# A change to a kernel

A Trainium2 kernel in raw Bass for eight cores. Each change is traced through the code before it is run; then its result is given, and at the end why.

## The inputs

From the reference program:

~~~python
kernel_name = 'mk_dlrm_tower_d1_rec_r8_bd1ec0'
~~~

The reference program's inputs, by name, type and shape, before any split over the cores:

~~~text
dense_ctx: float32 [512, 16]
ids: int32 [512, 39]
tbl_0: float32 [125000, 16]
tbl_1: float32 [1000, 16]
tbl_2: float32 [125000, 16]
tbl_3: float32 [12500, 16]
tbl_4: float32 [12500, 16]
tbl_5: float32 [1250, 16]
tbl_6: float32 [1000, 16]
tbl_7: float32 [1000, 16]
tbl_8: float32 [12500, 16]
tbl_9: float32 [1250, 16]
tbl_10: float32 [125000, 16]
tbl_11: float32 [1250, 16]
tbl_12: float32 [125000, 16]
tbl_13: float32 [1250, 16]
tbl_14: float32 [1250, 16]
tbl_15: float32 [1000, 16]
tbl_16: float32 [125000, 16]
tbl_17: float32 [12500, 16]
tbl_18: float32 [12500, 16]
tbl_19: float32 [125000, 16]
tbl_20: float32 [1000, 16]
tbl_21: float32 [125000, 16]
tbl_22: float32 [1250, 16]
tbl_23: float32 [1250, 16]
tbl_24: float32 [1250, 16]
tbl_25: float32 [125000, 16]
tbl_26: float32 [125000, 16]
tbl_27: float32 [12500, 16]
tbl_28: float32 [1000, 16]
tbl_29: float32 [1000, 16]
tbl_30: float32 [1250, 16]
tbl_31: float32 [125000, 16]
tbl_32: float32 [1250, 16]
tbl_33: float32 [1000, 16]
tbl_34: float32 [1250, 16]
tbl_35: float32 [12500, 16]
tbl_36: float32 [1000, 16]
tbl_37: float32 [12500, 16]
tbl_38: float32 [12500, 16]
W_top1: float32 [272, 512]
b_top1: float32 [512]
W_top2: float32 [512, 256]
b_top2: float32 [256]
W_top3: float32 [256, 1]
L0_rec_w0: float32 [39, 39, 128]
L0_rec_w1: float32 [39, 64, 128]
L0_rec_w2: float32 [39, 64, 128]
L0_rec_b0: float32 [128]
L0_rec_b1: float32 [128]
L0_rec_b2: float32 [128]
~~~

## The kernel

This version passes the check below. Lines that stand in the diff are not repeated here, as marked.

~~~python
from collections import namedtuple
from contextlib import ExitStack
import numpy as np
import concourse.bass as bass
from concourse import mybir
F32 = mybir.dt.float32
F32R = mybir.dt.float32r
I32 = mybir.dt.int32
ALU = mybir.AluOpType
ACT = mybir.ActivationFunctionType
AX_X = mybir.AxisListType.X
CORES = 8
BATCH = 512
ROWS = BATCH // CORES
FIELDS = 39
DIM = 16
MAPS = 128
HALF = MAPS // 2
DENSE = 16
HID1, HID2 = 512, 256
P = 128
CHUNK_ROWS = 16
CHUNKS = ROWS // CHUNK_ROWS
COLS = CHUNK_ROWS * DIM
# ... lines 25 to 38 stand in the diff
UNITS = L12_TILES // UNIT
L0_UNIT = 2
L0_UNITS = -(-L0_TILES // L0_UNIT)
LAST = UNITS - 1
LOWS = {
    (0, 0): "WWWW", (0, 1): "WWWW", (0, 2): "PPPP", (0, 3): "PPPP",
    (1, 0): "WVVVV", (1, 1): "WVVPV", (1, 2): "WPPPP", (1, 3): "WPPPP",
    (2, 0): "WPPPP", (2, 1): "WPPPP", (2, 2): "WPPPP", (2, 3): "WPPPV",
}
SPLIT_TILES = list(range(UNIT, UNIT * LAST)) + [PAIRED_TILE]
WHOLE_TILES = list(range(UNIT)) + list(range(UNIT * LAST, PAIRED_TILE))
STORED_TILES = SPLIT_TILES + WHOLE_TILES
Unit = namedtuple("Unit", "layer chunk g tiles low")
def unit(layer, chunk, g):
    size, n = (L0_UNIT, L0_TILES) if layer == 0 else (UNIT, L12_TILES)
    return Unit(layer, chunk, g, list(range(size * g, min(size * (g + 1), n))), LOWS[layer, chunk][g])
SEQUENCE = ("00:0 00:1 00:2 00:3 10:0 10:1 10:2 10:3 01:0 01:1 10:4 01:2 01:3 "
            "11:0 02:0 20:0 02:1 11:1 02:2 20:1 02:3 11:2 20:2 11:3 20:3 11:4 20:4 "
            "12:0 03:0 21:0 03:1 12:1 03:2 21:1 03:3 12:2 21:2 12:3 21:3 12:4 21:4 "
            "13:0 13:1 22:0 13:2 13:3 22:1 13:4 22:2 22:3 22:4 "
            "23:0 23:1 23:2 23:3 23:4")
ORDER = [unit(int(s[0]), int(s[1]), int(s[3])) for s in SEQUENCE.split()]
PLACE = {(u.layer, u.chunk, u.g): i for i, u in enumerate(ORDER)}
assert len(PLACE) == len(ORDER) == CHUNKS * (L0_UNITS + 2 * UNITS)
SPLITS = [i for i, u in enumerate(ORDER) if u.low != "W"]
PAIRS = [i for i, u in enumerate(ORDER) if u.layer > 0 and u.g == LAST]
# ... lines 65 to 70 stand in the diff
Z_BANKS = 4
STAGES = sorted(Z_BANK, key=lambda s: PLACE[s[0], s[1], 0])
def reads_of(layer):
# ... lines 74 to 88 stand in the diff
W1_SPLIT_BEFORE = PLACE[1, 0, 0]
W2_SPLIT_BEFORE = PLACE[0, 1, 0]
W0_SPLIT_BEFORE = PLACE[1, 1, 0]
TOWER_BEFORE = PLACE[2, 3, 3]
B_LAYERS, B_TOP1 = 0, 3
# ... lines 94 to 100 stand in the diff
            return ctx.enter_context(nc.sbuf_tensor(name, shape, dt))
        def bank(name):
# ... lines 103 to 113 stand in the diff
        w_whole = {k: sb(f"w{k}_whole", [P, len(WHOLE_TILES), MAPS]) for k in (1, 2)}
        w_hi = {k: sb(f"w{k}_hi", [P, len(SPLIT_TILES), MAPS], F32R) for k in (1, 2)}
        w_lo = {k: sb(f"w{k}_lo", [P, len(SPLIT_TILES), MAPS], F32R) for k in (1, 2)}
# ... lines 117 to 122 stand in the diff
        lows = sb("lows", [P, PART_SLOTS, UNIT, COLS], F32R)
        pair_parts = sb("pair_parts", [P, PAIR_SLOTS, COLS], F32R)
        direct2 = sb("direct2", [P, 2, COLS])
        feats = sb("feats", [P, 2, ROWS])
        y_sb = sb("y_sb", [1, ROWS])
        direct01 = x_rep
        def room(chunk, tile, rows, inner, count):
            tiles = -(-inner * count // COLS)
# ... lines 131 to 160 stand in the diff
        tower_in = sem("tower_in")
        rows_known = sem("rows_known")
        gathers_done = [sem(f"gathers_done{c}") for c in range(CHUNKS)]
        last_gathers_done = [sem(f"last_gathers_done{c}") for c in range(CHUNKS)]
        w0_added = sem("w0_added")
        w_hi_ready = {k: sem(f"w{k}_hi_ready") for k in range(3)}
        w_lo_ready = {k: sem(f"w{k}_lo_ready") for k in range(3)}
        x_stored = [sem(f"x_stored{c}") for c in range(CHUNKS)]
# ... lines 169 to 177 stand in the diff
        units_used = sem("units_used")
        xk_ready = [sem(f"xk_ready{c}") for c in range(CHUNKS)]
        z_out = [sem(f"z_out{b}") for b in range(Z_BANKS)]
        direct01_out = [sem(f"direct01_out{c}") for c in range(CHUNKS)]
        direct2_out = sem("direct2_out")
        direct01_summed = sem("direct01_summed")
        direct2_summed = sem("direct2_summed")
        tower_mm = sem("tower_mm")
        hid_ready = {"act": sem("hid_ready_act"), "dve": sem("hid_ready_dve")}
        y_ready = sem("y_ready")
        stored = sem("stored")
        block = ctx.enter_context(nc.Block())
        def first_of(loads, g):
            return max(g0 for g0, _ in loads if g0 <= g)
        def rows_of(i):
            return R0 if ORDER[i].layer == 0 else P
        def his_until(i):
            return SPLITS.index(i) + 1
        def lows_until(i):
            return sum(ORDER[j].low == ORDER[i].low for j in SPLITS if j <= i)
        def product_of(i):
            return products[0:rows_of(i), i % PRODUCT_SLOTS, 0:len(ORDER[i].tiles), :]
        def part_of(parts, i):
            return parts[0:rows_of(i), FULL_SPLITS.index(i) % PART_SLOTS, 0:len(ORDER[i].tiles), :]
        def paired(i):
# ... lines 203 to 208 stand in the diff
                u, lo = products[HALF:P, i % PRODUCT_SLOTS, UNIT - 1, :], hi
            else:
                u, hi, lo = product_of(i), part_of(highs, i), part_of(lows, i)
            return engine.tensor_tensor(lo, u, hi.bitcast(F32), ALU.subtract)
# ... lines 213 to 234 stand in the diff
                sp.dma_start(x_spread[:, c, PAIRED_TILE, :],
                             x_rows[c, FIELDS - 1, :].partition_broadcast(P)).then_inc(x_last_in[c], 16)
            def fill(c):
                sp.wait_ge(x_seeded[c], 2 * 16)
                for q0, q1 in FILLS[c]:
                    t0, t1 = q0 * UNIT, min(q1 * UNIT, PAIRED_TILE)
                    for a in range(1, SEED):
                        sp.dma_start(x_spread[a:P:SEED, c, t0:t1, :], x_spread[0:P:SEED, c, t0:t1, :]
# ... lines 243 to 278 stand in the diff
            sp.dma_start(wt1_sb, w_top1[0:2 * P, :].rearrange("(a p) m -> p a m", p=P)).then_inc(tower_in, 16)
            sp.dma_start(wt1d_sb, w_top1[2 * P:2 * P + DENSE, :]).then_inc(tower_in, 16)
            sp.dma_start(wt2_sb, w_top2.rearrange("(a p) m -> p a m", p=P)).then_inc(tower_in, 16)
            sp.dma_start(dense_sb[:, :], dense_t).then_inc(tower_in, 16)
            sp.wait_ge(y_ready, 1)
            sp.dma_start(out, y_sb[:, :]).then_inc(stored, 16)
            sp.wait_ge(stored, 16)
        @block.gpsimd
        def _(pool):
            pool.wait_ge(rows_known, 1)
            for c in range(CHUNKS):
                for i in range(SLOTS):
                    n, done = (P, gathers_done[c]) if i < SLOTS - 1 else (LAST_ROWS, last_gathers_done[c])
                    nc.gpsimd.indirect_dma_start(
                        out=gathered[0:n, c, i, :], out_offset=None, in_=tables,
                        in_offset=bass.IndirectOffsetOnAxis(
                            ap=rows_sb[0:n, c * SLOTS + i:c * SLOTS + i + 1], axis=0),
                    ).then_inc(done, 16)
            for i in SPLITS:
                if ORDER[i].low == "P":
                    pool.wait_ge(his_made, his_until(i))
                    if paired(i):
                        for c in range(CHUNKS):
                            pool.wait_ge(gathers_done[c], 16 * (SLOTS - 1))
                            pool.wait_ge(last_gathers_done[c], 16)
                    if lows_until(i) > 1:
                        pool.wait_ge(low_made["P"], lows_until(i) - 1)
                    low_part(nc.gpsimd, i).then_inc(low_made["P"], 1)
        @block.scalar
        def _(act):
            def store_x(c):
                def store(row, i0, i1, n):
                    rows = x_dram[c, row * CHUNK_ROWS:row * CHUNK_ROWS + (i1 - i0) * n, :]
                    act.dma_start(rows.rearrange("(i p) d -> p i d", p=n), gathered[0:n, c, i0:i1, :]
# ... lines 313 to 339 stand in the diff
                        act.wait_ge(direct2_summed, c - 1)
                    nc.scalar.activation(direct2[:, c % 2, :], zc, ACT.Relu, bias=small_sb[:, 2:3]).then_inc(read, 1)
# ... lines 342 to 368 stand in the diff
                    act.wait_ge(w0_added, 1)
                    nc.scalar.activation(w0_hi[:, :, :], w0_sb[:, :, :], ACT.Copy).then_inc(w_hi_ready[0], 1)
                if u.low != "W":
                    high_part(i)
                for layer, c in outs.get(i, ()):
                    stage_out(layer, c)
            for k in range(0, len(HIDDEN), 2):
                hidden, hid_bank, bias = HIDDEN[k]
                act.wait_ge(tower_mm, k + 1)
                nc.scalar.activation(hidden, hid_bank, ACT.Relu, bias=bias).then_inc(hid_ready["act"], 1)
            act.wait_ge(tower_mm, HID1 // P + HID2 // P + 1)
# ... lines 380 to 385 stand in the diff
                                        ALU.subtract).then_inc(w_lo_ready[k], 1)
            def multiply(i):
                layer, c, g, tiles, _ = ORDER[i]
# ... lines 389 to 411 stand in the diff
                dve.wait_ge(his_made, his_until(i))
                low_part(nc.vector, i).then_inc(low_made["V"], 1)
            def sum01(c):
                for layer in range(2):
                    dve.wait_ge(z_out[Z_BANK[layer, c]], reads_before((layer, c)) + 3)
                nc.vector.tensor_reduce(feats[:, 0, c * CHUNK_ROWS:(c + 1) * CHUNK_ROWS],
                                        direct01[:, c, :].rearrange("p (b d) -> p b d", d=DIM), AX_X, ALU.add
                                        ).then_inc(direct01_summed, 1)
            def sum2(c):
                dve.wait_ge(z_out[Z_BANK[2, c]], reads_before((2, c)) + 1)
# ... lines 422 to 439 stand in the diff
                    split_low(2, w_raw[2], w_lo[2], w_hi[2])
                if i == W0_SPLIT_BEFORE:
                    split_low(0, w0_sb[:, :, :], w0_lo, w0_hi)
                multiply(i)
                while waiting and waiting[0] <= i - LOW_AFTER:
                    lower(waiting.pop(0))
                if u.low == "V":
                    waiting.append(i)
                for summed, c in sums.get(i, ()):
                    summed(c)
            for i in waiting:
                lower(i)
            sum2(CHUNKS - 1)
            for k in range(1, len(HIDDEN), 2):
                hidden, hid_bank, bias = HIDDEN[k]
                dve.wait_ge(tower_mm, k + 1)
# ... lines 456 to 466 stand in the diff
                    pe.wait_ge(products_made, i + 1)
                    for k, t in enumerate(tiles):
# ... lines 469 to 475 stand in the diff
                        s = t if layer == 0 else SPLIT_TILES.index(t)
                        hi, lo = (w0_hi, w0_lo) if layer == 0 else (w_hi[layer], w_lo[layer])
# ... lines 478 to 500 stand in the diff
                    pe.wait_ge(w_whole_in[u.layer], 16)
                if u.layer > 0 and u.chunk == 0 and u.g == 1:
                    pe.wait_ge(w_lo_ready[u.layer], 1)
                if i == TOWER_BEFORE:
                    pe.wait_ge(tower_in, 4 * 16)
# ... lines 506 to 517 stand in the diff
            for a in range(HID1 // P):
                pe.wait_ge(hid_ready["act" if a % 2 == 0 else "dve"], a // 2 + 1)
                for m in range(HID2 // P):
                    mm = nc.tensor.matmul(hid2_banks[m], wt2_sb[:, a, m * P:(m + 1) * P], hid1[:, a, :],
                                          start=(a == 0), stop=(a == HID1 // P - 1))
                    if a == HID1 // P - 1:
                        mm.then_inc(tower_mm, 1)
            for m in range(HID2 // P):
                k = HID1 // P + m
                pe.wait_ge(hid_ready["act" if k % 2 == 0 else "dve"], k // 2 + 1)
                mm = nc.tensor.matmul(y_bank[0:1, :], small_sb[:, W_TOP3 + m:W_TOP3 + m + 1], hid2[:, m, :],
                                      start=(m == 0), stop=(m == HID2 // P - 1))
            mm.then_inc(tower_mm, 1)
def kernel(**inputs):
    import concourse.bacc as bacc
    from concourse.bass_utils import run_bass_kernel_spmd
    def arr(name):
        return np.ascontiguousarray(inputs[name])
    tables = [arr(f"tbl_{f}") for f in range(FIELDS)]
    starts = np.cumsum([0] + [t.shape[0] for t in tables[:-1]]).astype(np.int32)
    ids = arr("ids").astype(np.int32)
    padded = np.zeros((CORES, CHUNKS, CHUNK_ROWS, SLOTS * SLOT_FIELDS), np.int32)
    padded[..., :FIELDS] = ids.reshape(CORES, CHUNKS, CHUNK_ROWS, FIELDS)
    ids_laid = padded.reshape(CORES, CHUNKS, CHUNK_ROWS, SLOTS, SLOT_FIELDS).transpose(0, 4, 2, 1, 3).reshape(
        CORES, P, CHUNKS * SLOTS)
    bases = np.zeros(SLOTS * SLOT_FIELDS, np.int32)
    bases[:FIELDS] = starts
# ... lines 545 to 571 stand in the diff
        "w_top2": arr("W_top2"),
    }
    dense = arr("dense_ctx").reshape(CORES, ROWS, DENSE)
    feeds = [dict(shared,
# ... lines 576 to 582 stand in the diff
    interaction_tower(nc, *args)
    r = run_bass_kernel_spmd(nc, [{f"in_{k}": feed[k] for k in names} for feed in feeds],
                             core_ids=list(range(CORES)))
    return np.concatenate([r.results[core]["out_y"].reshape(ROWS, 1) for core in range(CORES)], axis=0)
~~~

## The check

Each version is built for the chip and then run in the instruction-level simulator with its race detector on. The run must end, and the outputs must be finite and agree with the reference within bounds. A version can fail by a data race, a semaphore race, a deadlock, NaN or inf, wrong values, a read of memory that it has not written, or a refusal by the build. The simulator fills memory that was never written with NaN and refuses most reads of bytes that still belong to an earlier tile. The race detector takes semaphore waits and drains, with what follows from them, as order. Queue order serves between TensorE's matmuls and transposes, except in the row-tile case below; on another engine it does not order a compute instruction's write after an earlier compute instruction's read, whatever the distance. It also counts as data races, when nothing orders them, two engines on one PSUM bank and 32-partition quadrant, reads included; two matmuls from different row tiles of one tiling mode into one bank and quadrant; and two Pool instructions in which different Q7 cores both read or both write the same 16 partitions, the cores being counted from each operand's start partition. A wait on an engine's compute instruction covers its earlier compute instructions. Most reads of SBUF or PSUM bytes last written under another tensor's name are refused, padding included.

## Change 1, to the kernel above

~~~diff
--- before.py
+++ after.py
@@ -25,14 +25,13 @@
 SLOT_FIELDS = P // CHUNK_ROWS
 SLOTS = -(-FIELDS // SLOT_FIELDS)
 LAST_ROWS = (FIELDS - SLOT_FIELDS * (SLOTS - 1)) * CHUNK_ROWS
-AGAIN_SLOTS = 3
-CIRCLE = FIELDS + AGAIN_SLOTS * SLOT_FIELDS
 REP = 3
-STEP = P // REP
-R0 = REP * STEP
+R0 = REP * FIELDS
 SHIFTS = (FIELDS + 1) // 2
 L0_TILES = -(-SHIFTS // REP)
-assert REP * L0_TILES - 1 + STEP <= CIRCLE
+CIRCLE = R0 + REP * (L0_TILES - 1)
+LOW_ROW = P // 2
+HL = LOW_ROW + FIELDS
 L12_TILES = -(-FIELDS // 2)
 PAIRED_TILE = L12_TILES - 1
 UNIT = 4
@@ -65,6 +64,17 @@
 FULL_SPLITS = [i for i in SPLITS if i not in PAIRS]
 STAGE_END = {(layer, c): max(PLACE[u.layer, u.chunk, u.g] for u in ORDER if (u.layer, u.chunk) == (layer, c))
              for layer in range(3) for c in range(CHUNKS)}
+SECOND_AFTER, USED = [], {}
+waiting = []
+for i, u in enumerate(ORDER):
+    late = list(waiting)
+    waiting = [i] if u.low != "W" else []
+    if waiting and STAGE_END[u.layer, u.chunk] == i:
+        late, waiting = late + waiting, []
+    SECOND_AFTER.append(late)
+    for j in ([i] if u.low == "W" else []) + late:
+        USED[j] = len(USED) + 1
+assert not waiting
 L0_ORDER = [i for i, u in enumerate(ORDER) if u.layer == 0]
 Z_BANK = {(0, 0): 0, (1, 0): 1, (0, 1): 2, (1, 1): 3, (0, 2): 0, (2, 0): 1, (1, 2): 0, (0, 3): 2, (2, 1): 1,
           (1, 3): 2, (2, 2): 3, (2, 3): 1}
@@ -74,15 +84,16 @@
     return 1 if layer == 2 else 3
 def reads_before(stage):
     return sum(reads_of(s[0]) for s in STAGES[:STAGES.index(stage)] if Z_BANK[s] == Z_BANK[stage])
-L0_LOADS = [[(0, 1), (1, L0_UNITS)]] + 3 * [[(0, L0_UNITS)]]
-FILLS = [[(1, 3), (3, UNITS)]] + 3 * [[(0, 2), (2, UNITS)]]
+DIRECT = 2
+FILLS = [[(2, 3), (3, UNITS)]] + 3 * [[(0, 2), (2, UNITS)]]
 SEED = 4
 PRODUCT_SLOTS = 6
 PART_SLOTS = 5
 PAIR_SLOTS = 2
 LOW_AFTER = 1
-STORE_BEFORE = {1: PLACE[0, 0, 3], 2: PLACE[0, 0, 3], 3: PLACE[1, 0, 3]}
+STORE_BEFORE = {1: PLACE[0, 0, 0], 2: PLACE[1, 0, 1], 3: PLACE[1, 0, 3]}
 COPY_BEFORE = {1: PLACE[0, 1, 0], 2: PLACE[0, 2, 0], 3: PLACE[0, 3, 0]}
+SHIFT_BEFORE = {(c, g): PLACE[0, c, max(g - 1, 0)] for c in range(1, CHUNKS) for g in range(L0_UNITS)}
 OUT_LAG = {(0, 0): 0, (1, 0): 1, (0, 1): 0, (1, 1): 2, (0, 2): 1, (2, 0): 2, (1, 2): 2, (0, 3): 1, (2, 1): 2,
            (1, 3): 2, (2, 2): 2, (2, 3): 0}
 W1_HIGH_BEFORE = PLACE[0, 0, 3]
@@ -94,7 +105,8 @@
 B_TOP2 = B_TOP1 + HID1 // P
 W_TOP3 = B_TOP2 + HID2 // P
 SMALL = W_TOP3 + HID2 // P
-def interaction_tower(nc, tables, ids_bases, small, w0_parts, w1, w2, dense_t, w_top1, w_top2, out):
+CONSTS = CIRCLE + SMALL
+def interaction_tower(nc, tables, ids_bases, consts, w0_parts, w1, w2, dense_t, w_top1, w_top2, out):
     ctx = ExitStack()
     with ctx:
         def sb(name, shape, dt=F32):
@@ -103,11 +115,12 @@
             return ctx.enter_context(nc.psum_tensor(name, [P, 2, COLS], F32))
         def sem(name):
             return ctx.enter_context(nc.semaphore(name))
-        x_dram = nc.dram_tensor("x_dram", (CHUNKS, CIRCLE * CHUNK_ROWS, DIM), F32, kind="Internal").ap()
+        x_dram = nc.dram_tensor("x_dram", (CHUNKS, FIELDS * CHUNK_ROWS, DIM), F32, kind="Internal").ap()
         x_rows = x_dram.rearrange("c (f b) d -> c f (b d)", b=CHUNK_ROWS)
         ids_sb = sb("ids_sb", [P, 2, CHUNKS * SLOTS], I32)
         rows_sb = sb("rows_sb", [P, CHUNKS * SLOTS], I32)
-        small_sb = sb("small_sb", [P, SMALL])
+        consts_sb = sb("consts_sb", [P, CONSTS])
+        circle_r = sb("circle_r", [HL, CIRCLE], F32R)
         w0_sb = sb("w0_sb", [R0, L0_TILES, MAPS])
         w0_hi = sb("w0_hi", [R0, L0_TILES, MAPS], F32R)
         w0_lo = sb("w0_lo", [R0, L0_TILES, MAPS], F32R)
@@ -117,6 +130,8 @@
         dense_sb = sb("dense_sb", [DENSE, ROWS])
         gathered = sb("gathered", [P, CHUNKS, SLOTS, DIM])
         x_rep = sb("x_rep", [P, CHUNKS, COLS])
+        x_twice = sb("x_twice", [HL, CHUNKS, COLS])
+        x_hl = sb("x_hl", [HL, CHUNKS, COLS], F32R)
         x_spread = sb("x_spread", [P, CHUNKS, L12_TILES, COLS])
         products = sb("products", [P, PRODUCT_SLOTS, UNIT, COLS])
         highs = sb("highs", [P, PART_SLOTS, UNIT, COLS], F32R)
@@ -131,30 +146,29 @@
             return x_spread[0:rows, chunk, tile:tile + tiles, :].rearrange("p a n -> p (a n)")[
                 :, 0:inner * count].rearrange("p (j s) -> p j s", s=inner)
         w_raw = {1: room(2, 0, P, MAPS, len(SPLIT_TILES)), 2: room(2, 7, P, MAPS, len(SPLIT_TILES))}
-        w0_raw = room(3, 0, R0, MAPS, 2 * L0_TILES)
-        SHIFT_HOME = {0: 7, 1: 0, 2: 7}
-        shifted = [x_spread[:, 3, SHIFT_HOME[c]:SHIFT_HOME[c] + L0_TILES, :] for c in range(3)]
-        shifted.append(sb("shifted3", [P, L0_TILES, COLS])[:, :, :])
+        w0_raw = room(3, 0, P, MAPS, 2 * L0_TILES)
         wt1_sb = room(0, 0, P, HID1, 2)
         wt1d_sb = room(0, 4, DENSE, HID1, 1)[:, 0, :]
         wt2_sb = room(0, 6, P, HID2, HID1 // P)
-        xk = [bank(f"xk{c}") for c in range(CHUNKS)]
+        circle_raw = consts_sb[0:HL, 0:CIRCLE]
+        small_sb = consts_sb[:, CIRCLE:CONSTS]
+        xk_banks = [bank(f"xk{i}") for i in range(2)]
         z_banks = [bank(f"z{i}") for i in range(Z_BANKS)]
-        xk_of = [b[:, 0, :] for b in xk]
-        x_of = [b[:, 1, :] for b in xk]
+        shift_banks = [bank(f"shifted{i}") for i in range(2)]
+        xk = [xk_banks[c % 2][:, c // 2, :] for c in range(CHUNKS)]
         z = {s: z_banks[b][:, 0, :] for s, b in Z_BANK.items()}
         tower_z = sorted((b for b in range(Z_BANKS) if b != Z_BANK[2, CHUNKS - 1]),
                          key=lambda b: max(STAGE_END[s] for s in STAGES if Z_BANK[s] == b))
-        hid1_banks = [b[:, 0, 0:ROWS] for b in xk[0:3]] + [z_banks[tower_z[0]][:, 0, 0:ROWS]]
+        hid1_banks = [b[:, 0, 0:ROWS] for b in (shift_banks[0], shift_banks[1], xk_banks[0], z_banks[tower_z[0]])]
         hid2_banks = [z_banks[b][:, 0, 0:ROWS] for b in tower_z[1:]]
-        y_bank = xk[0][:, 1, 0:ROWS]
+        y_bank = shift_banks[0][:, 1, 0:ROWS]
         hid1 = products[:, 0, 0:2, :].rearrange("p a n -> p (a n)")[:, 0:HID1 // P * ROWS].rearrange(
             "p (m b) -> p m b", b=ROWS)
         hid2 = products[:, 0, 2, 0:HID2 // P * ROWS].rearrange("p (m b) -> p m b", b=ROWS)
         HIDDEN = ([(hid1[:, m, :], hid1_banks[m], small_sb[:, B_TOP1 + m:B_TOP1 + m + 1]) for m in range(HID1 // P)]
                   + [(hid2[:, m, :], hid2_banks[m], small_sb[:, B_TOP2 + m:B_TOP2 + m + 1]) for m in range(HID2 // P)])
         ids_in = sem("ids_in")
-        small_in = sem("small_in")
+        consts_in = sem("consts_in")
         w0_in = sem("w0_in")
         w_split_in = {k: sem(f"w{k}_split_in") for k in (1, 2)}
         w_whole_in = {k: sem(f"w{k}_whole_in") for k in (1, 2)}
@@ -169,9 +183,13 @@
         x_spread_in = [[sem(f"x_spread_in{c}_{q}") for q in range(UNITS)] for c in range(CHUNKS)]
         x_seeded = [sem(f"x_seeded{c}") for c in range(CHUNKS)]
         x_last_in = [sem(f"x_last_in{c}") for c in range(CHUNKS)]
-        x_rep_ready = [sem(f"x_rep_ready{c}") for c in range(CHUNKS)]
+        circle_ready = sem("circle_ready")
+        x_cleared = sem("x_cleared")
+        x_twice_in = [sem(f"x_twice_in{c}") for c in range(CHUNKS)]
+        x_hi_made = sem("x_hi_made")
+        x_lo_made = sem("x_lo_made")
+        shift_made = sem("shift_made")
         x_rep_in = [sem(f"x_rep_in{c}") for c in range(CHUNKS)]
-        shifted_in = [[sem(f"shifted_in{c}_{g}") for g in range(L0_UNITS)] for c in range(CHUNKS)]
         products_made = sem("products_made")
         his_made = sem("his_made")
         low_made = {"V": sem("vector_lows"), "P": sem("pool_lows")}
@@ -203,6 +221,8 @@
             return i in PAIRS
         def pair_part(i):
             return pair_parts[:, PAIRS.index(i) % PAIR_SLOTS, :]
+        def shift_bank(c, g):
+            return shift_banks[(L0_UNITS * c + g) % 2]
         def low_part(engine, i):
             if paired(i):
                 hi = pair_part(i)[HALF:P, :]
@@ -213,22 +233,18 @@
         @block.sync
         def _(sp):
             sp.dma_start(ids_sb[:, :, :], ids_bases).then_inc(ids_in, 16)
+            sp.dma_start(consts_sb[:, :], consts).then_inc(consts_in, 16)
             sp.dma_start(w0_raw, w0_parts).then_inc(w0_in, 16)
-            sp.dma_start(small_sb[:, :], small).then_inc(small_in, 16)
             n = len(SPLIT_TILES)
             sp.dma_start(w_whole[1][:, :, :], w1[:, n:, :]).then_inc(w_whole_in[1], 16)
-            def load_rep(c):
-                rows = bass.AP(x_dram.tensor, c * CIRCLE * COLS, [[COLS, STEP], [0, REP], [1, COLS]])
+            def load_x(c):
+                for row in (0, LOW_ROW):
+                    sp.dma_start(x_twice[row:row + FIELDS, c, :], x_rows[c, :, :]).then_inc(x_twice_in[c], 16)
+                rows = bass.AP(x_dram.tensor, c * FIELDS * COLS, [[COLS, FIELDS], [0, REP], [1, COLS]])
                 sp.dma_start(x_rep[0:R0, c, :], rows).then_inc(x_rep_in[c], 16)
-            def load_shifted(c, g0, g1):
-                t0, t1 = g0 * L0_UNIT, min(g1 * L0_UNIT, L0_TILES)
-                rows = bass.AP(x_dram.tensor, (c * CIRCLE + t0) * COLS,
-                               [[COLS, STEP], [L0_TILES * COLS, REP], [1, (t1 - t0) * COLS]])
-                sp.dma_start(shifted[c][0:R0, t0:t1, :].rearrange("p t n -> p (t n)"), rows
-                             ).then_inc(shifted_in[c][g0], 16)
             def seed(c, t0):
                 for i in range(2):
-                    rows = bass.AP(x_dram.tensor, (c * CIRCLE + i * PAIRED_TILE + t0) * COLS,
+                    rows = bass.AP(x_dram.tensor, (c * FIELDS + i * PAIRED_TILE + t0) * COLS,
                                    [[0, HALF // SEED], [1, (PAIRED_TILE - t0) * COLS]])
                     sp.dma_start(x_spread[i * HALF:(i + 1) * HALF:SEED, c, t0:PAIRED_TILE, :].rearrange(
                         "p t n -> p (t n)"), rows).then_inc(x_seeded[c], 16)
@@ -243,36 +259,33 @@
                                      ).then_inc(x_spread_in[c][q0], 16)
             sp.wait_ge(gathers_done[0], 16 * (SLOTS - 1))
             sp.dma_start(w_raw[1], w1[:, 0:n, :]).then_inc(w_split_in[1], 16)
-            sp.wait_ge(x_stored[0], 3 * 16)
-            load_rep(0)
-            for g0, g1 in L0_LOADS[0]:
-                load_shifted(0, g0, g1)
-            for i in range(2):
-                rows = bass.AP(x_dram.tensor, i * PAIRED_TILE * COLS, [[0, HALF], [1, UNIT * COLS]])
-                sp.dma_start(x_spread[i * HALF:(i + 1) * HALF, 0, 0:UNIT, :].rearrange("p t n -> p (t n)"), rows
-                             ).then_inc(x_spread_in[0][0], 16)
-            seed(0, UNIT)
+            sp.wait_ge(x_cleared, 1)
+            sp.wait_ge(x_stored[0], 2 * 16)
+            load_x(0)
+            for g in range(DIRECT):
+                t0 = g * UNIT
+                for i in range(2):
+                    rows = bass.AP(x_dram.tensor, (i * PAIRED_TILE + t0) * COLS, [[0, HALF], [1, UNIT * COLS]])
+                    sp.dma_start(x_spread[i * HALF:(i + 1) * HALF, 0, t0:t0 + UNIT, :].rearrange("p t n -> p (t n)"),
+                                 rows).then_inc(x_spread_in[0][g], 16)
+                if g == 0:
+                    seed(0, DIRECT * UNIT)
             sp.dma_start(w_whole[2][:, :, :], w2[:, n:, :]).then_inc(w_whole_in[2], 16)
             fill(0)
-            sp.wait_ge(w0_added, 1)
-            sp.wait_ge(x_stored[1], 3 * 16)
-            load_rep(1)
-            load_shifted(1, 0, L0_UNITS)
+            sp.wait_ge(x_stored[1], 2 * 16)
+            load_x(1)
             sp.dma_start(w_raw[2], w2[:, 0:n, :]).then_inc(w_split_in[2], 16)
             seed(1, 0)
-            sp.wait_ge(products_made, STAGE_END[0, 0] + 1)
-            sp.wait_ge(x_stored[2], 3 * 16)
-            load_rep(2)
+            sp.wait_ge(x_stored[2], 2 * 16)
+            load_x(2)
             fill(1)
-            load_shifted(2, 0, L0_UNITS)
             sp.wait_ge(w_lo_ready[1], 1)
             sp.wait_ge(w_lo_ready[2], 1)
             seed(2, 0)
-            sp.wait_ge(x_stored[3], 3 * 16)
-            load_rep(3)
-            load_shifted(3, 0, L0_UNITS)
+            sp.wait_ge(x_stored[3], 2 * 16)
+            load_x(3)
             fill(2)
-            sp.wait_ge(products_made, max(STAGE_END[0, 1], STAGE_END[0, 2]) + 1)
+            sp.wait_ge(w0_added, 1)
             seed(3, 0)
             fill(3)
             sp.wait_ge(products_made, STAGE_END[2, 0] + 1)
@@ -313,27 +326,26 @@
                                   ).then_inc(x_stored[c], 16)
                 act.wait_ge(gathers_done[c], 16 * (SLOTS - 1))
                 store(0, 0, SLOTS - 1, P)
-                store(FIELDS, 0, AGAIN_SLOTS, P)
                 act.wait_ge(last_gathers_done[c], 16)
                 store(SLOT_FIELDS * (SLOTS - 1), SLOTS - 1, SLOTS, LAST_ROWS)
-            def copy_x(c):
-                act.wait_ge(x_rep_in[c], 16)
-                nc.scalar.activation(x_of[c][0:R0, :], x_rep[0:R0, c, :], ACT.Copy).then_inc(x_rep_ready[c], 1)
+            def split_x_high(c):
+                act.wait_ge(x_twice_in[c], 2 * 16)
+                nc.scalar.activation(x_hl[:, c, :], x_twice[:, c, :], ACT.Copy).then_inc(x_hi_made, 1)
             def high_part(i):
                 act.wait_ge(products_made, i + 1)
                 if paired(i):
                     n = PAIRS.index(i)
                     if n >= PAIR_SLOTS:
-                        act.wait_ge(units_used, PAIRS[n - PAIR_SLOTS] + 1)
+                        act.wait_ge(units_used, USED[PAIRS[n - PAIR_SLOTS]])
                     src, dst = products[:, i % PRODUCT_SLOTS, UNIT - 1, :], pair_part(i)
                 else:
                     n = FULL_SPLITS.index(i)
                     if n >= PART_SLOTS:
-                        act.wait_ge(units_used, FULL_SPLITS[n - PART_SLOTS] + 1)
+                        act.wait_ge(units_used, USED[FULL_SPLITS[n - PART_SLOTS]])
                     src, dst = product_of(i), part_of(highs, i)
                 nc.scalar.activation(dst, src, ACT.Copy).then_inc(his_made, 1)
             def stage_out(layer, c):
-                act.wait_ge(units_used, STAGE_END[layer, c] + 1)
+                act.wait_ge(units_used, USED[STAGE_END[layer, c]])
                 zc, read = z[layer, c], z_out[Z_BANK[layer, c]]
                 if layer == 2:
                     if c >= 2:
@@ -342,27 +354,28 @@
                     return
                 bias = small_sb[0:HALF, layer:layer + 1]
                 for half in (slice(0, HALF), slice(HALF, P)):
-                    nc.scalar.activation(xk_of[c][half, :], zc[0:HALF, :], ACT.Relu, bias=bias).then_inc(read, 1)
+                    nc.scalar.activation(xk[c][half, :], zc[0:HALF, :], ACT.Relu, bias=bias).then_inc(read, 1)
                 nc.scalar.activation(direct01[layer * HALF:(layer + 1) * HALF, c, :], zc[HALF:P, :], ACT.Relu,
                                      bias=small_sb[HALF:P, layer:layer + 1]).then_inc(read, 1)
             def split_high(k, raw, whole_in):
                 act.wait_ge(whole_in, 16)
                 nc.scalar.activation(w_hi[k][:, :, :], raw, ACT.Copy).then_inc(w_hi_ready[k], 1)
-            act.wait_ge(small_in, 16)
+            act.wait_ge(consts_in, 16)
+            nc.scalar.activation(circle_r[:, :], circle_raw, ACT.Copy).then_inc(circle_ready, 1)
             store_x(0)
-            copy_x(0)
+            split_x_high(0)
             outs = {}
             for stage, lag in OUT_LAG.items():
                 outs.setdefault(STAGE_END[stage] + lag, []).append(stage)
             for i, u in enumerate(ORDER):
+                if i == W1_HIGH_BEFORE:
+                    split_high(1, w_raw[1], w_split_in[1])
                 for c, at in STORE_BEFORE.items():
                     if at == i:
                         store_x(c)
                 for c, at in COPY_BEFORE.items():
                     if at == i:
-                        copy_x(c)
-                if i == W1_HIGH_BEFORE:
-                    split_high(1, w_raw[1], w_split_in[1])
+                        split_x_high(c)
                 if i == W2_SPLIT_BEFORE:
                     split_high(2, w_raw[2], w_split_in[2])
                 if i == W0_SPLIT_BEFORE:
@@ -380,6 +393,11 @@
             nc.scalar.activation(y_sb[:, :], y_bank[0:1, :], ACT.Copy).then_inc(y_ready, 1)
         @block.vector
         def _(dve):
+            def split_x_low(c):
+                dve.wait_ge(x_hi_made, c + 1)
+                hi = x_hl[LOW_ROW:HL, c, :]
+                nc.vector.tensor_tensor(hi, x_twice[LOW_ROW:HL, c, :], hi.bitcast(F32),
+                                        ALU.subtract).then_inc(x_lo_made, 1)
             def split_low(k, raw, lo, hi):
                 dve.wait_ge(w_hi_ready[k], 1)
                 nc.vector.tensor_tensor(lo[:, :, :], raw, hi[:, :, :].bitcast(F32),
@@ -389,23 +407,23 @@
                 if i >= PRODUCT_SLOTS:
                     before = i - PRODUCT_SLOTS
                     if ORDER[before].low == "W" or paired(before):
-                        dve.wait_ge(units_used, before + 1)
+                        dve.wait_ge(units_used, USED[before])
                     else:
                         dve.wait_ge(low_made[ORDER[before].low], lows_until(before))
                 n = rows_of(i)
                 if layer == 0:
-                    dve.wait_ge(x_rep_ready[c], 1)
-                    dve.wait_ge(shifted_in[c][first_of(L0_LOADS[c], g)], 16)
-                    spread, x = shifted[c][0:n, tiles[0]:tiles[0] + len(tiles), :], x_of[c][0:n, :]
+                    dve.wait_ge(x_rep_in[c], 16)
+                    dve.wait_ge(shift_made, L0_UNITS * c + g + 1)
+                    spread, x = shift_bank(c, g)[0:n, 0:len(tiles), :], x_rep[0:n, c, :]
                 else:
-                    if (c, g) == (0, 0):
-                        dve.wait_ge(x_spread_in[0][0], 2 * 16)
+                    if c == 0 and g < DIRECT:
+                        dve.wait_ge(x_spread_in[0][g], 2 * 16)
                     else:
                         dve.wait_ge(x_spread_in[c][first_of(FILLS[c], g)], 16 * (SEED - 1))
                     if g == LAST:
                         dve.wait_ge(x_last_in[c], 16)
                     dve.wait_ge(z_out[Z_BANK[layer - 1, c]], reads_before((layer - 1, c)) + 2)
-                    spread, x = x_spread[:, c, tiles[0]:tiles[0] + len(tiles), :], xk_of[c]
+                    spread, x = x_spread[:, c, tiles[0]:tiles[0] + len(tiles), :], xk[c]
                 nc.vector.tensor_tensor(product_of(i), spread, x.unsqueeze(1).to_broadcast([n, len(tiles), COLS]),
                                         ALU.mult).then_inc(products_made, 1)
             def lower(i):
@@ -422,18 +440,23 @@
                 nc.vector.tensor_reduce(feats[:, 1, c * CHUNK_ROWS:(c + 1) * CHUNK_ROWS],
                                         direct2[:, c % 2, :].rearrange("p (b d) -> p b d", d=DIM), AX_X, ALU.add
                                         ).then_inc(direct2_summed, 1)
+            nc.vector.memset(x_twice[32:LOW_ROW, :, :], 0.0).then_inc(x_cleared, 1)
             dve.wait_ge(ids_in, 16)
             nc.vector.tensor_tensor(rows_sb[:, :], ids_sb[:, 0, :], ids_sb[:, 1, :], ALU.add).then_inc(rows_known, 1)
             dve.wait_ge(w0_in, 16)
             dve.wait_ge(last_gathers_done[0], 16)
-            nc.vector.tensor_tensor(w0_sb[:, :, :], w0_raw[:, 0:L0_TILES, :], w0_raw[:, L0_TILES:, :],
+            nc.vector.tensor_tensor(w0_sb[:, :, :], w0_raw[0:R0, 0:L0_TILES, :], w0_raw[0:R0, L0_TILES:, :],
                                     ALU.add).then_inc(w0_added, 1)
+            split_x_low(0)
             sums = {}
             for (layer, c), lag in OUT_LAG.items():
                 if layer > 0 and (layer, c) != (2, CHUNKS - 1):
                     sums.setdefault(STAGE_END[layer, c] + lag + 2, []).append((sum01 if layer == 1 else sum2, c))
             waiting = []
             for i, u in enumerate(ORDER):
+                for c, at in COPY_BEFORE.items():
+                    if at == i:
+                        split_x_low(c)
                 if i == W1_SPLIT_BEFORE:
                     split_low(1, w_raw[1], w_lo[1], w_hi[1])
                 if i == W2_SPLIT_BEFORE:
@@ -456,11 +479,20 @@
                 nc.vector.tensor_scalar(hidden, hid_bank, bias, 0.0, ALU.add, ALU.max).then_inc(hid_ready["dve"], 1)
         @block.tensor
         def _(pe):
-            def accumulate(i):
+            def shift_x(c, g):
+                pe.wait_ge(x_lo_made, c + 1)
+                use = L0_UNITS * c + g
+                if use >= 2:
+                    pe.wait_ge(products_made, PLACE[0, (use - 2) // L0_UNITS, (use - 2) % L0_UNITS] + 1)
+                for k, t in enumerate(ORDER[PLACE[0, c, g]].tiles):
+                    last = nc.tensor.matmul(shift_bank(c, g)[0:R0, k, :], circle_r[:, REP * t:REP * t + R0],
+                                            x_hl[:, c, :], start=True, stop=True)
+                last.then_inc(shift_made, 1)
+            def first_pass(i):
                 layer, c, g, tiles, low = ORDER[i]
                 zc = z[layer, c]
                 n = rows_of(i)
-                end = L0_TILES - 1 if layer == 0 else L12_TILES - 1
+                end = L0_TILES - 1
                 if g == 0 and reads_before((layer, c)):
                     pe.wait_ge(z_out[Z_BANK[layer, c]], reads_before((layer, c)))
                 if low == "W" or paired(i):
@@ -469,7 +501,10 @@
                         if layer > 0 and t == PAIRED_TILE:
                             continue
                         w = w0_sb[0:n, t, :] if layer == 0 else w_whole[layer][:, WHOLE_TILES.index(t), :]
-                        last = nc.tensor.matmul(zc, w, product_of(i)[:, k, :], start=(t == 0), stop=(t == end))
+                        last = nc.tensor.matmul(zc, w, product_of(i)[:, k, :], start=(t == 0),
+                                                stop=(layer == 0 and t == end))
+                    if low == "W":
+                        last.then_inc(units_used, 1)
                 else:
                     pe.wait_ge(his_made, his_until(i))
                     for k, t in enumerate(tiles):
@@ -478,23 +513,36 @@
                         high = part_of(highs, i)[:, k, :]
                         nc.tensor.matmul(zc, hi[0:n, s, :], high, start=(t == 0), stop=False)
                         nc.tensor.matmul(zc, lo[0:n, s, :], high, start=False, stop=False)
+            def second_pass(i):
+                layer, c, g, tiles, low = ORDER[i]
+                zc = z[layer, c]
+                n = rows_of(i)
+                if paired(i):
+                    s = SPLIT_TILES.index(PAIRED_TILE)
+                    pe.wait_ge(low_made[low], lows_until(i))
+                    nc.tensor.matmul(zc, w_lo[layer][0:HALF, s, :], pair_part(i)[0:HALF, :], start=False, stop=False)
+                    last = nc.tensor.matmul(zc, w_hi[layer][:, s, :], pair_part(i), start=False, stop=True)
+                else:
                     pe.wait_ge(low_made[low], lows_until(i))
                     for k, t in enumerate(tiles):
                         s = t if layer == 0 else SPLIT_TILES.index(t)
                         hi = w0_hi if layer == 0 else w_hi[layer]
                         last = nc.tensor.matmul(zc, hi[0:n, s, :], part_of(lows, i)[:, k, :], start=False,
-                                                stop=(t == end))
-                if paired(i):
-                    s = SPLIT_TILES.index(PAIRED_TILE)
-                    pe.wait_ge(low_made[low], lows_until(i))
-                    nc.tensor.matmul(zc, w_lo[layer][0:HALF, s, :], pair_part(i)[0:HALF, :], start=False, stop=False)
-                    last = nc.tensor.matmul(zc, w_hi[layer][:, s, :], pair_part(i), start=False, stop=True)
+                                                stop=(layer == 0 and t == L0_TILES - 1))
                 last.then_inc(units_used, 1)
             def tower1(m, half, **ends):
                 return nc.tensor.matmul(hid1_banks[m], wt1_sb[:, half, m * P:(m + 1) * P], feats[:, half, :], **ends)
+            pe.wait_ge(circle_ready, 1)
+            shift_x(0, 0)
+            shift_x(0, 1)
             for i, u in enumerate(ORDER):
+                for (c, g), at in SHIFT_BEFORE.items():
+                    if at == i:
+                        shift_x(c, g)
                 if i == 0:
                     pe.wait_ge(w0_added, 1)
+                if u.layer == 0 and u.chunk == 0 and u.g + 2 < L0_UNITS:
+                    shift_x(0, u.g + 2)
                 if u.low != "W" and u.layer == 0:
                     pe.wait_ge(w_lo_ready[0], 1)
                 if u.layer > 0 and u.chunk == 0 and u.g == 0:
@@ -506,12 +554,14 @@
                     pe.wait_ge(direct01_summed, CHUNKS)
                     pe.wait_ge(products_made, STAGE_END[2, 2] + 1)
                     pe.wait_ge(z_out[tower_z[0]], sum(reads_of(s[0]) for s in STAGES if Z_BANK[s] == tower_z[0]))
-                    pe.wait_ge(small_in, 16)
+                    pe.wait_ge(products_made, STAGE_END[0, 3] + 1)
                     for m in range(HID1 // P):
                         nc.tensor.matmul(hid1_banks[m], wt1d_sb[:, m * P:(m + 1) * P], dense_sb[:, :],
                                          start=True, stop=False)
                         tower1(m, 0, start=False, stop=False)
-                accumulate(i)
+                first_pass(i)
+                for j in SECOND_AFTER[i]:
+                    second_pass(j)
             pe.wait_ge(direct2_summed, CHUNKS)
             for m in range(HID1 // P):
                 tower1(m, 1, start=False, stop=True).then_inc(tower_mm, 1)
@@ -545,27 +595,31 @@
     bases = np.tile(np.repeat(bases.reshape(SLOTS, SLOT_FIELDS).T, CHUNK_ROWS, axis=0), CHUNKS)
     f = np.arange(FIELDS)
     w0 = arr("L0_rec_w0")
-    upper = np.zeros((STEP, REP, L0_TILES, MAPS), np.float32)
-    lower = np.zeros_like(upper)
+    w0_parts = np.zeros((P, 2, L0_TILES, MAPS), np.float32)
     for s in range(SHIFTS):
         j, t = divmod(s, L0_TILES)
-        upper[f, j, t] = w0[f, (f + s) % FIELDS]
+        w0_parts[REP * f + j, 0, t] = w0[f, (f + s) % FIELDS]
         if s:
-            lower[f, j, t] = w0[(f + s) % FIELDS, f]
-    w0_parts = np.concatenate([upper.reshape(R0, L0_TILES, MAPS), lower.reshape(R0, L0_TILES, MAPS)], axis=1)
+            w0_parts[REP * f + j, 1, t] = w0[(f + s) % FIELDS, f]
+    w0_parts = w0_parts.reshape(P, 2 * L0_TILES, MAPS)
+    consts = np.zeros((P, CONSTS), np.float32)
+    for q in range(CIRCLE):
+        field = (q // REP + L0_TILES * (q % REP)) % FIELDS
+        consts[field, q] = 1
+        consts[LOW_ROW + field, q] = 1
     def split_first(w):
         fields = [(t, t + PAIRED_TILE) for t in range(PAIRED_TILE)] + [(FIELDS - 1, FIELDS - 1)]
         halves = w.reshape(FIELDS, HALF, MAPS)[np.array(fields)]
         return np.ascontiguousarray(halves.reshape(L12_TILES, P, MAPS)[STORED_TILES].transpose(1, 0, 2))
     def column(name, parts):
         return np.ascontiguousarray(arr(name).reshape(parts, P).T)
-    small = np.concatenate([
+    consts[:, CIRCLE:] = np.concatenate([
         column("L0_rec_b0", 1), column("L0_rec_b1", 1), column("L0_rec_b2", 1),
         column("b_top1", HID1 // P), column("b_top2", HID2 // P), column("W_top3", HID2 // P)], axis=1)
     shared = {
         "tables": np.concatenate(tables, axis=0),
-        "small": np.ascontiguousarray(small),
-        "w0_parts": np.ascontiguousarray(w0_parts),
+        "consts": consts,
+        "w0_parts": w0_parts,
         "w1": split_first(arr("L0_rec_w1")),
         "w2": split_first(arr("L0_rec_w2")),
         "w_top1": arr("W_top1"),
@@ -576,7 +630,7 @@
                   ids_bases=np.ascontiguousarray(np.stack([ids_laid[core], bases], axis=1)),
                   dense_t=np.ascontiguousarray(dense[core].T)) for core in range(CORES)]
     nc = bacc.Bacc("TRN2", target_bir_lowering=False, num_devices=1)
-    names = ("tables", "ids_bases", "small", "w0_parts", "w1", "w2", "dense_t", "w_top1", "w_top2")
+    names = ("tables", "ids_bases", "consts", "w0_parts", "w1", "w2", "dense_t", "w_top1", "w_top2")
     args = [nc.dram_tensor(f"in_{k}", feeds[0][k].shape, mybir.dt.from_np(feeds[0][k].dtype),
                            kind="ExternalInput").ap() for k in names]
     args.append(nc.dram_tensor("out_y", (1, ROWS), F32, kind="ExternalOutput").ap())
~~~

### Trace

1. Hunks, in the diff's order.
- Constants: `R0` = 117, `L0_TILES` = 7, `CIRCLE` = 135, `LOW_ROW` = 64, `HL` = 103.
- `SECOND_AFTER` and `USED` give the new order of second passes and the counts on `units_used`.
- `DIRECT`, `FILLS`, `STORE_BEFORE` and `SHIFT_BEFORE` move issue points. `small` becomes `consts`.
- `x_dram` shrinks to 39 fields. New SBUF buffers are `circle_r`, `x_twice` and `x_hl`; `shifted3` goes.
- PSUM: four `xk` banks become two `xk_banks`, and two `shift_banks` are added.
- Semaphores: `circle_ready`, `x_cleared`, `x_twice_in`, `x_hi_made`, `x_lo_made` and `shift_made` come; `x_rep_ready` and `shifted_in` go.
- SP: loads are reordered and `load_x` is new. ACT: `split_x_high`, and waits through `USED`. DVE: memset, `split_x_low`, and layer 0 operands changed. PE: `shift_x`, `first_pass`, `second_pass`.
- Host: `w0_parts` rows are 3f+j, and `consts` holds the one-hot circle.

2. Layer 0 mapping. Column q = 3t+3f+j of the circle names field (f+t+7j) mod 39, and output row 3f+j takes it. `x_rep` with `[[COLS, FIELDS], [0, REP], ...]` puts field f on row 3f+j. `w0_parts[REP*f+j, 0, t]` has s = 7j+t. These agree. For j=2, t=6, s would be 20 and the weights stay zero. The last slice is 18:135, inside `CIRCLE`. The values hold.

3. Does the K=103 matmul read unwritten rows? Rows 0..38 and 64..102 come by DMA, and rows 39..63 from `memset(x_twice[32:LOW_ROW, :, :], 0.0)`. SP waits `x_cleared` before `load_x(0)`, so the overlap on rows 32..38 is ordered. ACT waits `x_twice_in[c]` at 32. DVE waits `x_hi_made` and replaces rows 64..102, with both inputs starting at partition 64. PE waits `x_lo_made`. Everything is written, and the circle is zero on rows 39..63.

4. SBUF bytes per partition.
- `x_spread` 81920, `products` 24576, `highs` and `lows` 40960, `pair_parts` and `direct2` 4096, `feats` and `y_sb` 768: 152320.
- `x_rep`, `x_twice` and `x_hl` 12288, `gathered` 1280: 165888.
- `w_whole` 7168, `w_hi` and `w_lo` 26624, the three w0 buffers 10752: 210432.
- `dense_sb` 256, consts 584, circle 540, ids 160, rows 80: 212052.
The Trainium skill's SBUF page leaves about 208 KiB, or about 212,800 bytes. It fits, by about 750 bytes. PSUM takes 2+4+2 = 8 banks of 2048 bytes, exactly all of it.

5. Indices in `ORDER`: 00 at 0..3; 10 at 4,5,6,7,10; 01 at 8,9,11,12; 11 at 13,17,21,23,25; 02 at 14,16,18,20; 20 at 15,19,22,24,26; 12 starts at 27; 03 at 28,30,32,34; 21 at 29,33,36,38,40.

6. Shift banks. Use 0 is written to bank 0 and use 1 to bank 1. Use 2 waits `products_made` ≥ `PLACE[0,0,0]+1` = 1, and DVE makes product 0 after `shift_made` ≥ 1. Use 4 (chunk 1, g 0, issued before unit 8) waits for product 2, and use 8 (before unit 14) for product 11. Each PE write to a shift bank is thus after the DVE read of that bank's previous use. DVE waits the full count after the last matmul of the unit, and the tensor engine page has matmuls ending in order. Each `start=True` clears bits, not data, and both column halves are single matmuls. No collision here.

7. Can PE, DVE and ACT deadlock around unit 8? DVE there waits ACT's `split_x_high(1)`. ACT reaches it after `high_part(7)`, which needs product 7, already made. ACT's `stage_out(0, 0)` needs `USED[3]`; PE runs both pending second passes after unit 3, fed by Pool. Unit 7's low comes after `multiply(8)`, while PE issues `shift_x(1, 0)` before it needs that low. SP issues `load_x(1)` before any wait that depends on it. There is no cycle.

8. `x_rep` doubles as `direct01`. DVE now reads it in every layer 0 product of chunk c. `stage_out(0, c)` writes it after `units_used` ≥ `USED[STAGE_END[0, c]]`, and PE's use of those units follows their products. Ordered.

9. Now `xk = [xk_banks[c % 2][:, c // 2, :] ...]`. `bank` allocates `[P, 2, COLS]` F32: 2·256·4 = 2048 bytes, one bank. Chunks 0 and 2 therefore share one bank, in different halves, and so do chunks 1 and 3. Before the change, each chunk had a bank of its own. Does any ACT write for chunk 2 meet a DVE read for chunk 0?
- ACT: `STAGE_END[0, 2]` = 20 with lag 1, so at loop trip 21 it runs `high_part(21)`, then `stage_out(0, 2)`: `act.wait_ge(units_used, USED[STAGE_END[layer, c]])`, then `nc.scalar.activation(xk[c][half, :], ...)` into `xk_banks[0]`, over both partition halves.
- DVE: units 22, 24 and 26 are layer 2 of chunk 0 and read `xk[0]`, also in `xk_banks[0]`, on 128 partitions.

10. Is the write ordered after the reads? ACT has seen `products_made` ≥ 22 from `high_part(21)`, which covers products 0..21. `USED[20]` comes from PE's second pass of unit 20, run right after first pass 20 because it ends its stage. That pass needs `his_made` for 20 and Pool's low of 20. Neither waits for product 22.

11. Are the reads ordered after the write? `multiply(22)` reuses the slot of unit 16, low "P", and waits `low_made["P"]` for 16. It then waits the fill and last-tile semaphores as applicable, and `z_out[1]` for stage (1, 0), long since met. `multiply(24)` has `before` = 18, also "P". Between them `lower(21)` waits `his_made` for 21, which ACT increments before `stage_out(0, 2)`, not after. `multiply(26)` waits the low of 20. `z_out[0]` for stage (0, 2) is first waited on at unit 27. So products 22 and 24 have no order with the write in either direction.

12. Different columns do not excuse it: the Trainium skill's PSUM page makes any two engines on one bank and quadrant collide, even at disjoint columns. The check counts that as a data race. The odd pair repeats it: `stage_out(0, 3)` at trip 35 writes `xk_banks[1]` while units 36 and 38 read `xk[1]`.

13. Tower banks: at unit 54, PE waits products of all of (2, 2) and (0, 3) before it writes `xk_banks[0]` and the shift banks, and unit 54 itself uses `xk[3]` in the other bank. That closes.

14. Weighing: mapping, initialisation, space and waits for the new shift path hold. The shared `xk` bank leaves ACT writes and DVE reads unordered from trip 21 on. The forecast is a data race by PSUM bank conflict.

Verdict before the run: it fails with a data race (chance of passing: 4 in 100).

### Result

The version failed with a data race.

~~~text
PsumBankConflict: PSUM bank conflict (core 0): Activation WRITE(xk0) and the earlier DVE READ(xk0) both use PSUM bank 0, partitions 0-31, and nothing orders them: the earlier instruction is DVE instruction #43 and engine Activation is only synchronized with DVE instructions through #37.
Prior Instruction I-666 : DVE TensorTensor wait:S[z_out1]>=2 out=[dt.float32@products_set+2048:[[6144, 128], [1, 1024]]] in=[dt.float32@x_spread_set+4096:[[20480, 128], [1, 1024]], dt.float32@xk0_set:[[512, 128], [0, 4], [1, 256]]] op=AluOpType.mult  update:S[products_made]++1
Current Instruction I-402 : ACT Activation wait:S[units_used]>=21 out=[dt.float32@xk0_set+256:[[512, 64], [1, 256]]] in=[dt.float32@z0_set:[[512, 64], [1, 256]], dt.float32@consts_sb_set+135:[[146, 64], [1, 1]], 1, 0] func=ActivationFunctionType.Relu  update:S[z_out0]++1
~~~

## Trying a fix

Steps 9 to 12 found this fault. `xk0` is `xk_banks[0]`; Activation's write at +256, after `units_used` >= 21 = `USED[20]`, is `stage_out(0, 2)`. DVE instruction #43 reads `xk[0]` from tile 16 into slot 2: unit 26. Order must reach product 26, and product 40 for `xk_banks[1]`.

~~~diff
--- before.py
+++ after.py
@@ -95,5 +95,5 @@
 COPY_BEFORE = {1: PLACE[0, 1, 0], 2: PLACE[0, 2, 0], 3: PLACE[0, 3, 0]}
 SHIFT_BEFORE = {(c, g): PLACE[0, c, max(g - 1, 0)] for c in range(1, CHUNKS) for g in range(L0_UNITS)}
-OUT_LAG = {(0, 0): 0, (1, 0): 1, (0, 1): 0, (1, 1): 2, (0, 2): 1, (2, 0): 2, (1, 2): 2, (0, 3): 1, (2, 1): 2,
+OUT_LAG = {(0, 0): 0, (1, 0): 1, (0, 1): 0, (1, 1): 2, (0, 2): 6, (2, 0): 2, (1, 2): 2, (0, 3): 6, (2, 1): 2,
            (1, 3): 2, (2, 2): 2, (2, 3): 0}
 W1_HIGH_BEFORE = PLACE[0, 0, 3]
~~~

The lags put the two `stage_out` calls at trips 26 and 40, after `high_part(26)` and `high_part(40)` have waited for `products_made` 27 and 41, so the last reads of `xk[0]` and `xk[1]` precede the writes. The risk is a deadlock, but units 27 and 41 are the first to need these outputs, and highs, lows and slots up to 26 and 40 do not. A later fault, hidden behind this one, remains possible. Chance of passing: 84 in 100.

The patched version passed the check.

The run confirms that trips 26 and 40 end the reported race without deadlock and show no second fault; the patched version was not run on a chip. The patch cures the fault and keeps the shared banks. It gives up the early output of `stage_out(0, 2)` and `stage_out(0, 3)` beside the layer 2 reads. The lag for `(0, 3)` was not tested alone; no other place needs mending.

## Why change 1 failed

The rule that decides the case is stated by the check: two engines on one PSUM bank and 32-partition quadrant need an order, reads included, whatever the columns. Before the change, `bank(f"xk{c}")` gave each chunk a bank of its own, and that was the protection. A chip can be harmed: the Trainium skill's PSUM page reports `PSUM_COLLISION`, with wrong reads, even at disjoint columns (not run here).

The trace in hindsight. The forecast was right, and by the true cause. Steps 9 to 12 decided it. Step 11 concludes only for "products 22 and 24"; product 26, the one reported, is equally unordered, since its wait for the low of 20 does not reach the ACT write. The message settles that doubt: ACT is synchronised only through #37.

Step 7 is false at "PE runs both pending second passes after unit 3, fed by Pool": `LOWS[0, 0]` is "WWWW", so units 0 to 3 have no second pass and `USED[3]` is 4. Its conclusion stands.

The odd pair in step 12 was not reported. Product 40 belongs to it as well as products 36 and 38. The patched version orders all three before the write at trip 40. The sum of 212052 bytes recounts correctly.

To carry over. When a change packs per-chunk PSUM tiles into halves of one bank, check every access by one engine, read or write, against every access by another engine to the same bank and quadrant, the neighbouring half included, and find the wait that orders each pair.
